# A change to a kernel

A Trainium2 kernel in Tile for eight cores. Each change is traced through the code before it is run; then its result is given, and at the end why.

## The inputs

From the reference program:

~~~python
kernel_name = 'mk_conv_attn_hybrid_d2_conv_nchw512_r4_4c7895'
~~~

The reference program's inputs, by name, type and shape, before any split over the cores:

~~~text
x: bfloat16 [4, 128, 16, 16]
L0_conv_wq: bfloat16 [16, 128]
L0_conv_bq: bfloat16 [16]
L0_conv_wk: bfloat16 [16, 128]
L0_conv_bk: bfloat16 [16]
L0_conv_wv: bfloat16 [128, 128]
L0_conv_bv: bfloat16 [128]
L0_conv_gamma: bfloat16 [1]
L1_attn_Wk: bfloat16 [128, 128]
L1_attn_Wq: bfloat16 [128, 128]
L1_attn_Wv: bfloat16 [128, 128]
L1_ffn_gate_w: bfloat16 [8, 128]
L1_ffn_w1: bfloat16 [8, 512, 128]
L1_ffn_b1: bfloat16 [8, 512]
L1_ffn_w2: bfloat16 [8, 128, 512]
L1_ffn_b2: bfloat16 [8, 128]
~~~

## The kernel

This version passes the check below.

~~~python
import numpy as np
import ml_dtypes
import concourse.bass as bass
import concourse.tile as tile
from concourse import mybir
from concourse.libnrt import (
    PhysicalAddress,
    get_dma_mask_from_physical,
    logical_to_physical_core_id,
)
F32 = mybir.dt.float32
BF = mybir.dt.bfloat16
ACT = mybir.ActivationFunctionType
ALU = mybir.AluOpType
AX = mybir.AxisListType
GROUPS = [list(range(8))]
SHIFT = 0.25
def input_shard_spec():
    img = ("core_a", "core_b")
    return {
        "x": (img, None, None, None),
        "L1_ffn_b1": (("core_a", "core_b", "hbm"), None),
        "L1_ffn_w1": (("core_a", "core_b", "hbm"), None, None),
        "L1_ffn_w2": (("core_a", "core_b", "hbm"), None, None),
    }
def _consts():
    bf = ml_dtypes.bfloat16
    ident = np.eye(128, dtype=np.float32).astype(bf)
    p = np.arange(128)
    wp = (p // 16) % 2
    masks = np.stack([wp == 0, wp == 1], axis=1).astype(np.float32)
    return ident, masks
def kernel(tc: tile.TileContext, ins: dict, outs: list) -> None:
    nc = tc.nc
    out = outs[0]
    ident_np, masks_np = _consts()
    ident_d = nc.inline_tensor(ident_np, name="c_ident")
    masks_d = nc.inline_tensor(masks_np, name="c_masks")
    xd = ins["x"][:, :, :, :].rearrange("b c h w -> (b c) (h w)")
    mm = nc.tensor.matmul
    E_ = mybir.EngineType
    with (
        tc.sbuf_pool(name="sb", bufs=1) as sb,
        tc.sbuf_pool(name="wk2", bufs=2) as sb2,
        tc.sbuf_pool(name="wk4", bufs=4) as sb4,
        tc.psum_pool(name="pa", bufs=4) as pa,
        tc.psum_pool(name="pb", bufs=2) as pb,
        tc.psum_pool(name="pc", bufs=1) as pc,
        tc.psum_pool(name="pd", bufs=1) as pd,
        tc.manual_schedule(engines={E_.PE, E_.DVE, E_.Activation, E_.Pool, E_.SP}),
    ):
        def T_(shape, dt, name):
            return sb.tile(shape, dt, name=name)
        wq = T_([16, 128], BF, "wq")
        wk = T_([16, 128], BF, "wk")
        bq = T_([16, 1], BF, "bq")
        x = T_([128, 256], BF, "x")
        ident = T_([128, 128], BF, "ident")
        hp_mask = T_([128, 2], F32, "hp_mask")
        w1n = T_([128, 4, 128], BF, "w1n")
        w2n = T_([128, 512], BF, "w2n")
        wvn = T_([128, 128], BF, "wvn")
        bvz = T_([128, 128], BF, "bvz")
        gam = T_([128, 1], BF, "gam")
        Wq = T_([128, 128], BF, "Wq")
        Wk = T_([128, 128], BF, "Wk")
        Wv = T_([128, 128], BF, "Wv")
        Wkm = T_([128, 2, 128], BF, "Wkm")
        gwn = T_([8, 128], BF, "gwn")
        b1 = T_([1, 512], BF, "b1")
        b1s = T_([1, 128], BF, "b1s")
        cen = T_([128, 128], BF, "cen")
        w1t = T_([128, 512], BF, "w1t")
        ident2 = T_([128, 128, 2], BF, "ident2")
        b2 = T_([128, 128], BF, "b2")
        combb = T_([128, 128], BF, "combb")
        ones = T_([128, 128], BF, "ones")
        eps = T_([128, 1], F32, "eps")
        wT = T_([128, 1024], BF, "wT")
        wall = T_([128, 8, 1024], BF, "wall")
        G = T_([128, 8, 128], BF, "G")
        va = T_([128, 2, 8, 17], BF, "va")
        xt1 = T_([128, 128], BF, "xt1")
        xt1o = T_([128, 128], BF, "xt1o")
        warm_n = [0]
        def warm(n, cols=512, pool=None, tag="d", tail=0):
            if not n:
                return
            warm_n[0] += 1
            w = (pool or pd).tile([128, 512], F32, name=f"warm{warm_n[0]}", tag=tag)
            for c in [cols] * n + [tail] * (tail > 0):
                mm(
                    w[:, 0:c],
                    lhsT=ones[:],
                    rhs=ones[:].unsqueeze(1).broadcast_to([128, 4, 128])[:, 0 : c // 128],
                    start=True,
                    stop=True,
                )
        def fill(n):
            for _ in range(n):
                mm(TO[:, 384:512], lhsT=ones[:], rhs=ones[:], start=True, stop=True, skip_group_check=True)
        nc.sync.dma_start(out=wq[:], in_=ins["L0_conv_wq"][:, :])
        nc.scalar.dma_start(out=wk[:], in_=ins["L0_conv_wk"][:, :])
        nc.gpsimd.dma_start(out=bq[:], in_=ins["L0_conv_bq"][:].unsqueeze(1))
        nc.sync.dma_start(out=x[:], in_=xd)
        nc.scalar.preload_act_table_set("natural_log_exp_and_others")
        nc.scalar.dma_start(out=ident[:], in_=ident_d[:, :])
        nc.sync.dma_start(out=wvn[:], in_=ins["L0_conv_wv"][:, :])
        nc.scalar.dma_start(out=w2n[:], in_=ins["L1_ffn_w2"][0, :, :])
        nc.sync.dma_start(out=w1n[:], in_=ins["L1_ffn_w1"][0, :, :].rearrange("(k p) d -> p k d", p=128))
        nc.vector.memset(ones[:], 1.0)
        nc.vector.memset(bvz[:], 0.0)
        nc.vector.memset(b1s[:], 1.0 / (128 * SHIFT))
        nc.vector.memset(eps[:], 1e-5)
        nc.vector.memset(b2[:], 0.0)
        nc.vector.memset(combb[:], 0.0)
        half = nc.vector.partition_id() % 2
        nc.gpsimd.dma_start(out=bvz[0:1, :], in_=ins["L0_conv_bv"][:].unsqueeze(0))
        nc.gpsimd.dma_start(out=gam[:], in_=ins["L0_conv_gamma"][:].unsqueeze(0).broadcast_to([128, 1]))
        nc.gpsimd.dma_start(out=hp_mask[:], in_=masks_d[:, :])
        nc.sync.dma_start(out=b1[:], in_=ins["L1_ffn_b1"][:, :])
        nc.sync.dma_start(out=Wk[:], in_=ins["L1_attn_Wk"][:, :])
        nc.sync.dma_start(out=Wq[:], in_=ins["L1_attn_Wq"][:, :])
        nc.sync.dma_start(out=Wv[:], in_=ins["L1_attn_Wv"][:, :])
        nc.sync.dma_start(out=gwn[:], in_=ins["L1_ffn_gate_w"][:, :])
        nc.sync.dma_start(out=b2[0:8, :], in_=ins["L1_ffn_b2"][:, :])
        warm(4, tail=384)
        m_ps = pa.tile([128, 256], F32, name="m_ps", tag="a")
        mm(m_ps[:, 0:128], lhsT=wq[:], rhs=wk[:], start=True, stop=True)
        M = T_([128, 128], BF, "M")
        nc.vector.tensor_copy(M[:], m_ps[:, 0:128])
        xp = x[:].rearrange("c (h g k) -> c k g h", h=16, g=4)
        xdup = T_([128, 4, 4, 2, 16], BF, "xdup")
        nc.vector.tensor_copy(xdup[:, :, :, 1, :], xp)
        u_ps = pa.tile([128, 1], F32, name="u_ps", tag="a")
        mm(u_ps[:], lhsT=wk[:], rhs=bq[:], start=True, stop=True)
        u = T_([128, 1], F32, "u")
        nc.scalar.copy(u[:], u_ps[:])
        warm(1)
        v_ps = [pb.tile([128, 2, 128], F32, name=f"v_ps{i}", tag="b") for i in range(2)]
        q_ps = pa.tile([128, 16, 2, 8], F32, name="q_ps", tag="a")
        mm(q_ps[:], lhsT=M[:], rhs=x[:].rearrange("c (h p w) -> c h p w", h=16, p=2), start=True, stop=True)
        qs = T_([128, 4, 2, 16], BF, "qs")
        nc.vector.tensor_scalar(
            qs[:].rearrange("c w a h -> c h a w"),
            q_ps[:, :, bass.ds(half, 1), :].rearrange("c h o (a w) -> c h (o a) w", a=2),
            u[:, 0:1],
            None,
            op0=ALU.add,
        )
        t_ps = pd.tile([128, 128], BF, name="t_ps", tag="d")
        wvT = T_([128, 128], BF, "wvT")
        nc.tensor.transpose(t_ps[:], wvn[:], ident[:])
        for i in range(2):
            mm(
                v_ps[i][:],
                lhsT=ones[:],
                rhs=bvz[:].unsqueeze(1).broadcast_to([128, 2, 128]),
                start=True,
                stop=True,
                skip_group_check=True,
            )
        nc.scalar.copy(wvT[:], t_ps[:])
        exch = tc.collective(replica_groups=GROUPS, shared_outs=[xt1o[:], wall[:]], sems=2)
        cc1 = exch.__enter__()
        nc.gpsimd.tensor_copy(xdup[:, :, :, 0, :], xp)
        nc.gpsimd.memset(va[:], 1.0)
        nc.gpsimd.tensor_scalar(cen[:], ident[:], -1.0 / 128, None, op0=ALU.add)
        nc.gpsimd.tensor_copy(ident2[:], ident[:].unsqueeze(2).broadcast_to([128, 128, 2]))
        xlp = T_([128, 2, 16, 4], BF, "xlp")
        nc.vector.tensor_copy(
            xlp[:].rearrange("c a v w -> c a w v"),
            x[:, bass.ds(half * 128, 128)].rearrange("c (a w v) -> c a w v", a=2, w=4),
        )
        A = T_([128, 4, 16, 4], BF, "A")
        E = [pa.tile([128, 2, 16, 4], F32, name=f"E{i}", tag="a") for i in range(2)]
        mg = T_([128, 2], F32, "mg")
        VT = T_([128, 2, 4, 128], BF, "VT")
        nc.vector.tensor_tensor(mg[:], hp_mask[:], gam[:].broadcast_to([128, 2]), op=ALU.mult)
        for i in range(2):
            for kg in range(4):
                for wi in range(4):
                    mm(
                        E[i][kg * 32 : kg * 32 + 32, :, :, wi],
                        lhsT=qs[:, wi].rearrange("c a h -> c (a h)"),
                        rhs=x[:, kg * 64 + i * 32 : kg * 64 + i * 32 + 32],
                        start=(wi == 0),
                        stop=True,
                        tile_position=(0, kg * 32),
                        skip_group_check=True,
                    )
        def emit_v(ki):
            mm(
                v_ps[ki // 2][:, ki % 2, :],
                lhsT=xdup[:, ki].rearrange("c g p h -> c (g p h)"),
                rhs=wvT[:],
                start=False,
                stop=True,
                skip_group_check=True,
            )
        mx = T_([128, 4, 4], BF, "mx")
        ex = T_([128, 4, 16, 4], BF, "ex")
        sm = T_([128, 4, 4], F32, "sm")
        rc = T_([128, 4, 4], BF, "rc")
        ki2 = [slice(2 * i, 2 * i + 2) for i in range(2)]
        emit_v(0)
        emit_v(1)
        for i in range(2):
            nc.vector.tensor_reduce(
                mx[:, ki2[i]], E[i][:].rearrange("p k v w -> p k w v"), axis=AX.X, op=ALU.max, negate=True
            )
        for i in range(2):
            mm(
                E[i][:],
                lhsT=ident[:],
                rhs=mx[:, ki2[i]].unsqueeze(2).broadcast_to([128, 2, 16, 4]),
                start=False,
                stop=True,
                skip_group_check=True,
            )
            nc.scalar.activation(ex[:, ki2[i]], E[i][:], ACT.Exp)
        emit_v(2)
        emit_v(3)
        nc.vector.tensor_scalar(VT[:, 0, 0:2], v_ps[0][:], mg[:, 0:1], None, op0=ALU.mult)
        for i in range(2):
            nc.vector.tensor_reduce(
                sm[:, ki2[i]], ex[:, ki2[i]].rearrange("p k v w -> p k w v"), axis=AX.X, op=ALU.add
            )
        for wh, i in ((0, 1), (1, 0), (1, 1)):
            nc.scalar.activation(VT[:, wh, ki2[i]], v_ps[i][:], ACT.Copy, scale=mg[:, wh : wh + 1])
        with nc.allow_low_precision(reason="softmax normaliser"):
            nc.vector.reciprocal(rc[:], sm[:])
        nc.vector.tensor_tensor(A[:], ex[:], rc[:].unsqueeze(2).broadcast_to([128, 4, 16, 4]), op=ALU.mult)
        TO = pc.tile([128, 512], F32, name="TO", tag="c")
        T = TO[:, 0:128]
        O01 = TO[:, 256:324].rearrange("n (h d) -> n h d", h=4)
        mm(T, lhsT=xlp[:].rearrange("c a v w -> c (a v w)"), rhs=ident[:], start=True, stop=True, skip_group_check=True)
        w1t_ps = pa.tile([128, 512], BF, name="w1t_ps", tag="a")
        w2t_ps = pa.tile([128, 512], BF, name="w2t_ps", tag="a")
        for k in range(4):
            nc.tensor.transpose(w1t_ps[:, k * 128 : k * 128 + 128], w1n[:, k, :], ident[:])
        warm(1)
        for k in range(4):
            nc.tensor.transpose(w2t_ps[:, k * 128 : k * 128 + 128], w2n[:, k * 128 : k * 128 + 128], ident[:])
        nc.scalar.copy(w1t[:], w1t_ps[:])
        for wh in range(2):
            for ki in range(4):
                mm(
                    TO[64 * wh : 64 * wh + 64, 0:128],
                    lhsT=A[:, ki].rearrange("p v w -> p (v w)"),
                    rhs=VT[:, wh, ki, :],
                    start=False,
                    stop=True,
                    tile_position=(0, 64 * wh),
                    skip_group_check=True,
                )
        w1c_ps = pb.tile([128, 512], F32, name="w1c_ps", tag="b")
        mm(w1c_ps[:], lhsT=cen[:], rhs=w1t[:], start=True, stop=True, skip_group_check=True)
        mm(w1c_ps[:], lhsT=b1s[:], rhs=b1[:], start=False, stop=True, skip_group_check=True)
        nc.gpsimd.memset(G[:], 0.0)
        nc.gpsimd.memset(Wkm[:], 0.0)
        for hp in range(2):
            nc.gpsimd.tensor_copy(
                Wkm[:, hp].rearrange("c (g p d) -> c g p d", g=4, p=2)[:, :, hp],
                Wk[:].rearrange("c (g p d) -> c g p d", g=4, p=2)[:, :, hp],
            )
        def ln_stats(src, n, name):
            st = T_([128, n, 6], F32, name + "_st")
            mv = T_([128, n, 2], F32, name + "_mv")
            for j in range(n):
                nc.vector.bn_stats(st[:, j, :], src[j])
            for j in range(n):
                nc.vector.bn_aggr(mv[:, j, :], st[:, j, :])
            return mv, ln_rstd(mv, n, name)
        def ln_rstd(mv, n, name):
            ln = T_([128, n], F32, name + "_ln")
            rs = T_([128, n], F32, name + "_rs")
            nc.scalar.activation(ln[:], mv[:, :, 1], ACT.Ln, bias=eps[:])
            nc.scalar.activation(rs[:], ln[:], ACT.Exp, scale=-0.5)
            return rs
        def ln_center(dst, src, mv, j):
            nc.vector.tensor_scalar(dst, src, mv[:, j, 0:1], None, op0=ALU.subtract)
        g_ps = pd.tile([128, 8], BF, name="g_ps", tag="d")
        nc.tensor.transpose(g_ps[:], gwn[:], ident[0:8, 0:8])
        warm(2, 512, pa, "a")
        mv1, rs1 = ln_stats([T], 1, "l1")
        xc1 = T_([128, 128], BF, "xc1")
        xn1 = T_([128, 128], BF, "xn1")
        xt1_ps = pd.tile([128, 128], BF, name="xt1_ps", tag="d")
        ln_center(xc1[:], T, mv1, 0)
        gwT = T_([128, 8], BF, "gwT")
        nc.scalar.copy(gwT[:], g_ps[:])
        nc.scalar.copy(wT[:, 0:512], w1c_ps[:])
        nc.scalar.copy(wT[:, 512:1024], w2t_ps[:])
        nc.vector.tensor_scalar(xn1[:], xc1[:], rs1[:, 0:1], None, op0=ALU.mult)
        fill(5)
        nc.tensor.transpose(xt1_ps[:], xn1[:], ident[:])
        fill(6)
        nc.vector.tensor_copy(xt1[:], xt1_ps[:])
        for arm in tc.SwitchCoreId([mybir.EngineType.Pool], n=128):
            me = arm.logical % 8
            a_, b_ = (logical_to_physical_core_id(arm.logical - me + r, arm.node_id_4) for r in (me, me ^ 1))
            dst = PhysicalAddress.from_phys(b_, node_id=arm.node_id_4)
            mask = get_dma_mask_from_physical(a_, b_)
            cc1.remote_dma(
                xt1o[:],
                xt1[:],
                remote_sem=cc1.sems[0],
                pid=dst.pnc,
                routing_id=dst.rid,
                dma_engine_mask=mask,
            )
            cc1.wait_inc(
                cc1.sems[0], bin(get_dma_mask_from_physical(b_, a_)).count("1"), acquire=[xt1o[:]]
            )
        inc = cc1.remote_dma_broadcast_einops(wall[:], wT[:], remote_sem=cc1.sems[1], repeat="R p f -> S p R f")
        cc1.wait_inc(cc1.sems[1], inc, acquire=[wall[:]])
        exch.__exit__(None, None, None)
        xch = [xt1, xt1o]
        kp = pa.tile([128, 2, 128], F32, name="kp", tag="a")
        for hp in range(2):
            mm(kp[:, hp], lhsT=Wkm[:, hp], rhs=xt1[:], start=True, stop=True, skip_group_check=True)
        q2 = T_([128, 2, 128], BF, "q2")
        kb = T_([128, 2, 128], BF, "kb")
        def emit_q(j):
            qp = pd.tile([128, 128], F32, name="qp", tag="d")
            mm(qp[:], lhsT=Wq[:], rhs=xch[j][:], start=True, stop=True)
            nc.scalar.copy(q2[:, j], qp[:])
        def emit_va(j):
            vp = pb.tile([128, 128], F32, name="vp", tag="b")
            mm(vp[:], lhsT=xch[j][:], rhs=Wv[:], start=True, stop=True)
            nc.scalar.copy(va[:, j, :, 0:16], vp[:].rearrange("m (h d) -> m h d", h=8))
        emit_q(0)
        nc.vector.tensor_copy(kb[:], kp[:])
        emit_va(0)
        S, D, ST, AT = [], [], {}, {}
        q2f = q2[:].rearrange("k j m -> k (j m)")
        def emit_S(g, j):
            r = slice(32 * g, 32 * g + 32)
            if j == 0:
                S.append(pa.tile([128, 2, 256], F32, name="S", tag="a"))
            for hp in range(2):
                mm(
                    S[g][:, hp, 126:255] if j else S[g][:, hp, 128:256],
                    lhsT=kb[r, hp, :],
                    rhs=q2f[r, 127:256] if j else q2f[r, 0:128],
                    start=(j == 0 and hp == 0),
                    stop=True,
                    tile_position=(32 * g, 0),
                    skip_group_check=True,
                )
        D2 = T_([128, 2, 128], BF, "D2")
        nm2 = T_([128, 2], F32, "nm2")
        def emit_mx(g, j):
            if j == 0:
                nc.vector.tensor_reduce(S[g][:, :, 255], S[g][:, :, 128:255], axis=AX.X, op=ALU.max)
                return
            n_ = nm2 if g == 2 else T_([128, 2], F32 if g < 3 else BF, f"nm{g}")
            nc.vector.tensor_reduce(
                n_[:],
                S[g][:, :, 126:256],
                axis=AX.X,
                op=ALU.max,
                negate=True,
            )
            if g == 3:
                nc.vector.tensor_scalar(D2[:, 1], ident[:], nm2[:, 1:2], None, op0=ALU.mult)
                d_ = T_([128, 128, 2], BF, f"D{g}")
                nc.vector.tensor_tensor(
                    d_[:], ident2[:], n_[:].unsqueeze(1).broadcast_to([128, 128, 2]), op=ALU.mult
                )
                D.append(d_[:].rearrange("p n h -> p h n"))
            else:
                d_ = D2 if g == 2 else T_([128, 2, 128], BF, f"D{g}")
                nc.gpsimd.tensor_tensor(d_[:, 0], ident[:], n_[:, 0:1].broadcast_to([128, 128]), op=ALU.mult)
                if g < 2:
                    nc.scalar.activation(d_[:, 1], ident[:], ACT.Copy, scale=n_[:, 1:2])
                D.append(d_[:])
        def emit_ST(g):
            r = slice(32 * g, 32 * g + 32)
            pool, tag = ((pb, "b"), (pb, "b"), (pa, "a"), (pd, "d"))[g]
            ST[g] = pool.tile([128, 2, 2, 128], F32, name="ST", tag=tag)
            for mt in range(2):
                mm(
                    ST[g][:, mt],
                    lhsT=q2[r, mt],
                    rhs=kb[r, :, :],
                    start=(mt == 0),
                    stop=True,
                    tile_position=(32 * g, 0),
                    skip_group_check=True,
                )
        fill(6)
        for g in range(4):
            emit_S(g, 0)
        fill(3)
        emit_q(1)
        fill(5)
        for g in range(3):
            emit_mx(g, 0)
        emit_S(0, 1)
        emit_S(1, 1)
        emit_va(1)
        emit_ST(0)
        emit_ST(3)
        emit_mx(0, 1)
        emit_S(2, 1)
        emit_mx(3, 0)
        emit_ST(1)
        emit_S(3, 1)
        emit_mx(1, 1)
        emit_mx(2, 1)
        emit_mx(3, 1)
        def emit_sh(g):
            mm(
                ST[g][:],
                lhsT=ones[:],
                rhs=D[g].unsqueeze(1).broadcast_to([128, 2, 2, 128]),
                start=False,
                stop=True,
                skip_group_check=True,
            )
            at_ = sb2.tile([128, 2, 2, 128], BF, name="AT", tag="AT")
            nc.scalar.activation(at_[:], ST[g][:], ACT.Exp, scale=0.25)
            AT[g] = at_
        def emit_O(g):
            O, h0 = (O01, 0) if g < 2 else (O23[:], 4)
            for hp in range(2):
                for mt in range(2):
                    mm(
                        O[:, 2 * g + hp - h0, :],
                        lhsT=AT[g][:, mt, hp, :],
                        rhs=va[:, mt, 2 * g + hp, :],
                        start=(mt == 0),
                        stop=(mt == 1),
                    )
        rec = T_([128, 8], F32, "rec")
        at = T_([128, 8, 16], F32, "at")
        t2 = T_([128, 128], F32, "t2")
        st2 = T_([128, 2, 6], F32, "st2")
        def emit_t2(i, O, h0, h1):
            cs = slice(16 * h0, 16 * h1)
            nc.vector.reciprocal(rec[:, h0:h1], O[:, :, 16])
            nc.vector.tensor_tensor(
                at[:, h0:h1],
                O[:, :, 0:16],
                rec[:, h0:h1].unsqueeze(2).broadcast_to([128, h1 - h0, 16]),
                op=ALU.mult,
            )
            nc.vector.tensor_tensor(t2[:, cs], at[:, h0:h1].rearrange("n h d -> n (h d)"), T[:, cs], op=ALU.add)
            nc.vector.bn_stats(st2[:, i, :], t2[:, cs])
        emit_ST(2)
        fill(2)
        emit_sh(0)
        emit_sh(1)
        fill(5)
        emit_sh(2)
        emit_O(0)
        emit_sh(3)
        emit_O(1)
        emit_t2(0, O01, 0, 4)
        O23 = pa.tile([128, 4, 17], F32, name="O23", tag="a")
        emit_O(2)
        warm(1, 512, pb, "b")
        emit_O(3)
        emit_t2(1, O23[:], 4, 8)
        warm(7, 512, pb, "b")
        mv2 = T_([128, 1, 2], F32, "mv2")
        nc.vector.bn_aggr(mv2[:, 0, :], st2[:])
        rs2 = ln_rstd(mv2, 1, "l2")
        nc.scalar.preload_act_table(ACT.Gelu)
        xc2 = T_([128, 128], BF, "xc2")
        xn2 = T_([128, 128], BF, "xn2")
        ln_center(xc2[:], t2[:], mv2, 0)
        nc.vector.tensor_scalar(xn2[:], xc2[:], rs2[:, 0:1], None, op0=ALU.mult)
        xt2_ps = pd.tile([128, 128], BF, name="xt2_ps", tag="d")
        nc.tensor.transpose(xt2_ps[:], xn2[:], ident[:])
        xt2 = T_([128, 128], BF, "xt2")
        xs2 = T_([128, 128], BF, "xs2")
        nc.vector.tensor_scalar(xs2[:], xt2_ps[:], SHIFT, None, op0=ALU.add)
        nc.vector.tensor_copy(xt2[:], xt2_ps[:])
        H = {}
        def emit_h(e):
            H[e] = pa.tile([128, 4, 128], F32, name="H", tag="a")
            for k in range(4):
                mm(
                    H[e][:, k, :],
                    lhsT=wall[:, e, k * 128 : k * 128 + 128],
                    rhs=xs2[:],
                    start=True,
                    stop=True,
                    skip_group_check=True,
                )
        hg = {}
        def emit_gelu(e, k0=0, k1=4):
            if e not in hg:
                hg[e] = sb4.tile([128, 4, 128], BF, name="hg", tag="hg")
            nc.scalar.activation(hg[e][:, k0:k1], H[e][:, k0:k1], ACT.Gelu)
        y = {}
        def emit_y(e):
            y[e] = (pd if e % 3 == 2 else pb).tile([128, 128], F32, name="y", tag="d" if e % 3 == 2 else "b")
            for k in range(4):
                mm(
                    y[e][:],
                    lhsT=hg[e][:, k, :],
                    rhs=wall[:, e, 512 + k * 128 : 512 + k * 128 + 128],
                    start=(k == 0),
                    stop=(k == 3),
                )
        acc = [t2, None]
        def emit_acc(e):
            last = e >= 4
            nxt = T_([128, 128], BF if last else F32, f"acc{e}")
            i = e % 2
            if acc[i] is None:
                nc.vector.tensor_scalar(nxt[:], y[e][:], comb[:, e : e + 1], None, op0=ALU.mult)
            else:
                nc.vector.scalar_tensor_tensor(
                    nxt[:], y[e][:], comb[:, e : e + 1], acc[i][:], op0=ALU.mult, op1=ALU.add
                )
            acc[i] = nxt
        emit_h(0)
        gl_ps = pd.tile([128, 8], F32, name="gl_ps", tag="d")
        mm(gl_ps[:], lhsT=xt2[:], rhs=gwT[:], start=True, stop=True)
        emit_gelu(0)
        emit_h(1)
        emit_h(2)
        emit_h(3)
        top = T_([128, 8], F32, "top")
        nc.vector.max(top[:], gl_ps[:])
        dv = T_([128, 1], F32, "dv")
        nc.vector.tensor_tensor(dv[:], top[:, 0:1], top[:, 1:2], op=ALU.subtract)
        th = T_([128, 1], F32, "th")
        nc.scalar.activation(th[:], dv[:], ACT.Tanh, scale=0.5)
        emit_gelu(1)
        hsel = T_([128, 8], F32, "hsel")
        nc.vector.tensor_scalar(hsel[:], gl_ps[:], top[:, 1:2], 0.5, op0=ALU.is_ge, op1=ALU.mult)
        sgn = T_([128, 8], F32, "sgn")
        nc.vector.scalar_tensor_tensor(sgn[:], gl_ps[:], top[:, 0:1], hsel[:], op0=ALU.is_equal, op1=ALU.subtract)
        comb = T_([128, 8], F32, "comb")
        nc.vector.scalar_tensor_tensor(comb[:], sgn[:], th[:, 0:1], hsel[:], op0=ALU.mult, op1=ALU.add)
        nc.gpsimd.tensor_copy(combb[:, 0:8], comb[:])
        c7 = T_([128, 128], BF, "c7")
        nc.gpsimd.tensor_copy(c7[:], comb[:, 7:8].broadcast_to([128, 128]))
        F = pc.tile([128, 512], F32, name="F", tag="c")
        f_ps, cb_ps, ct_ps = F[:, 0:128], F[:, 128:256], F[:, 256:384]
        combT = T_([128, 128], BF, "combT")
        cb = T_([128, 128], BF, "cb")
        hs = T_([128, 4, 128], BF, "hs")
        y6 = T_([128, 128], BF, "y6")
        def emit_hs(k0, k1):
            nc.vector.tensor_tensor(
                hs[:, k0:k1], hg[7][:, k0:k1], cb[:].unsqueeze(1).broadcast_to([128, k1 - k0, 128]), op=ALU.mult
            )
        def emit_f(k0, k1):
            for k in range(k0, k1):
                mm(
                    f_ps,
                    lhsT=wall[:, 7, 512 + k * 128 : 512 + k * 128 + 128],
                    rhs=hs[:, k, :],
                    start=False,
                    stop=True,
                    skip_group_check=True,
                )
        def emit_fT(src):
            mm(f_ps, lhsT=src, rhs=ident[:], start=False, stop=True, skip_group_check=True)
        emit_gelu(2)
        emit_y(0)
        emit_h(4)
        emit_acc(0)
        emit_gelu(3)
        emit_y(1)
        emit_h(5)
        emit_acc(1)
        emit_gelu(4)
        emit_y(2)
        mm(ct_ps, lhsT=combb[:], rhs=ident[:], start=True, stop=True, skip_group_check=True)
        mm(cb_ps, lhsT=c7[:], rhs=ident[:], start=True, stop=True, skip_group_check=True)
        emit_acc(2)
        nc.vector.tensor_copy(combT[:], ct_ps)
        nc.vector.tensor_copy(cb[:], cb_ps)
        emit_h(6)
        emit_gelu(5)
        emit_y(3)
        emit_acc(3)
        emit_h(7)
        emit_gelu(6)
        emit_y(4)
        emit_acc(4)
        emit_gelu(7, 0, 2)
        emit_y(5)
        emit_acc(5)
        mm(f_ps, lhsT=b2[:], rhs=combT[:], start=True, stop=True, skip_group_check=True)
        emit_gelu(7, 2, 4)
        emit_y(6)
        nc.scalar.activation(y6[:], y[6][:], ACT.Copy, scale=comb[:, 6:7])
        emit_hs(0, 2)
        emit_hs(2, 4)
        emit_fT(acc[0][:])
        emit_fT(acc[1][:])
        emit_f(0, 2)
        emit_fT(y6[:])
        emit_f(2, 4)
        fin = T_([128, 128], BF, "fin")
        nc.vector.tensor_copy(
            fin[:].rearrange("d (a w v) -> d a v w", a=2, w=4), f_ps.rearrange("d (a v w) -> d a v w", a=2, v=16)
        )
        with tc.collective(replica_groups=GROUPS, shared_outs=[G[:]], sems=1) as cc:
            for arm in tc.SwitchCoreId([mybir.EngineType.Pool], n=128):
                me = arm.logical % 8
                base = arm.logical - me
                def phys(rank):
                    return logical_to_physical_core_id(base + rank, arm.node_id_4)
                dst = PhysicalAddress.from_phys(phys(0), node_id=arm.node_id_4)
                mask = get_dma_mask_from_physical(phys(me), phys(0))
                for r in range(8):
                    if r == me:
                        cc.remote_dma(
                            G[:, r, :],
                            fin[:],
                            remote_sem=cc.sems[0],
                            pid=dst.pnc,
                            routing_id=dst.rid,
                            dma_engine_mask=mask,
                        )
                if me == 0:
                    total = sum(bin(get_dma_mask_from_physical(phys(r), phys(0))).count("1") for r in range(8))
                    cc.wait_inc(cc.sems[0], total, acquire=[G[:]])
        nc.sync.dma_start(
            out=out[:, :, :, :].rearrange("b c h w -> c b (h w)"),
            in_=G[:].rearrange("c (b s) t -> c b (s t)", b=4),
        )
~~~

## The check

Each version is built for the chip and then run in the instruction-level simulator with its race detector on. The run must end, and the outputs must be finite and agree with the reference within bounds. A version can fail by a data race, a semaphore race, a deadlock, NaN or inf, wrong values, a read of memory that it has not written, or a refusal by the build. The simulator fills memory that was never written with NaN and refuses most reads of bytes that still belong to an earlier tile. Tile gives a tile its slot at its first write; tiles of one tag take their slots in the order in which the code first writes them, while other ready work may be reordered; a deadlock over slots is found when the kernel is built.

## Change 1, to the kernel above

~~~diff
--- before.py
+++ after.py
@@ -1,5 +1,4 @@
 import numpy as np
-import ml_dtypes
 import concourse.bass as bass
 import concourse.tile as tile
 from concourse import mybir
@@ -23,19 +22,15 @@
         "L1_ffn_w1": (("core_a", "core_b", "hbm"), None, None),
         "L1_ffn_w2": (("core_a", "core_b", "hbm"), None, None),
     }
-def _consts():
-    bf = ml_dtypes.bfloat16
-    ident = np.eye(128, dtype=np.float32).astype(bf)
+def _masks():
     p = np.arange(128)
     wp = (p // 16) % 2
     masks = np.stack([wp == 0, wp == 1], axis=1).astype(np.float32)
-    return ident, masks
+    return masks
 def kernel(tc: tile.TileContext, ins: dict, outs: list) -> None:
     nc = tc.nc
     out = outs[0]
-    ident_np, masks_np = _consts()
-    ident_d = nc.inline_tensor(ident_np, name="c_ident")
-    masks_d = nc.inline_tensor(masks_np, name="c_masks")
+    masks_d = nc.inline_tensor(_masks(), name="c_masks")
     xd = ins["x"][:, :, :, :].rearrange("b c h w -> (b c) (h w)")
     mm = nc.tensor.matmul
     E_ = mybir.EngineType
@@ -54,6 +49,8 @@
         wq = T_([16, 128], BF, "wq")
         wk = T_([16, 128], BF, "wk")
         bq = T_([16, 1], BF, "bq")
+        bqf = T_([16, 1], F32, "bqf")
+        wqkT = T_([128, 2, 32], BF, "wqkT")
         x = T_([128, 256], BF, "x")
         ident = T_([128, 128], BF, "ident")
         hp_mask = T_([128, 2], F32, "hp_mask")
@@ -101,15 +98,25 @@
                 mm(TO[:, 384:512], lhsT=ones[:], rhs=ones[:], start=True, stop=True, skip_group_check=True)
         nc.sync.dma_start(out=wq[:], in_=ins["L0_conv_wq"][:, :])
         nc.scalar.dma_start(out=wk[:], in_=ins["L0_conv_wk"][:, :])
+        nc.vector.memset(ones[:], 1.0)
+        nc.vector.memset(ident[:], 0.0)
+        nc.gpsimd.affine_select(
+            out=ident[:],
+            in_=ident[:],
+            compare_op=ALU.not_equal,
+            fill=1.0,
+            base=0,
+            pattern=[[-1, 128]],
+            channel_multiplier=1,
+        )
         nc.gpsimd.dma_start(out=bq[:], in_=ins["L0_conv_bq"][:].unsqueeze(1))
         nc.sync.dma_start(out=x[:], in_=xd)
         nc.scalar.preload_act_table_set("natural_log_exp_and_others")
-        nc.scalar.dma_start(out=ident[:], in_=ident_d[:, :])
         nc.sync.dma_start(out=wvn[:], in_=ins["L0_conv_wv"][:, :])
         nc.scalar.dma_start(out=w2n[:], in_=ins["L1_ffn_w2"][0, :, :])
         nc.sync.dma_start(out=w1n[:], in_=ins["L1_ffn_w1"][0, :, :].rearrange("(k p) d -> p k d", p=128))
-        nc.vector.memset(ones[:], 1.0)
         nc.vector.memset(bvz[:], 0.0)
+        nc.vector.memset(wqkT[:], 0.0)
         nc.vector.memset(b1s[:], 1.0 / (128 * SHIFT))
         nc.vector.memset(eps[:], 1e-5)
         nc.vector.memset(b2[:], 0.0)
@@ -125,29 +132,30 @@
         nc.sync.dma_start(out=gwn[:], in_=ins["L1_ffn_gate_w"][:, :])
         nc.sync.dma_start(out=b2[0:8, :], in_=ins["L1_ffn_b2"][:, :])
         warm(4, tail=384)
-        m_ps = pa.tile([128, 256], F32, name="m_ps", tag="a")
-        mm(m_ps[:, 0:128], lhsT=wq[:], rhs=wk[:], start=True, stop=True)
-        M = T_([128, 128], BF, "M")
-        nc.vector.tensor_copy(M[:], m_ps[:, 0:128])
+        w_ps = pa.tile([128, 2, 32], F32, name="w_ps", tag="a")
+        mm(w_ps[:, 0, 0:16], lhsT=wq[:], rhs=ident[0:16, 0:16], start=True, stop=True, skip_group_check=True)
+        mm(w_ps[:, 1, 0:16], lhsT=wk[:], rhs=ident[0:16, 0:16], start=True, stop=True, skip_group_check=True)
+        nc.vector.tensor_copy(wqkT[:, :, 0:16], w_ps[:, :, 0:16])
+        warm(1, tail=128)
         xp = x[:].rearrange("c (h g k) -> c k g h", h=16, g=4)
         xdup = T_([128, 4, 4, 2, 16], BF, "xdup")
         nc.vector.tensor_copy(xdup[:, :, :, 1, :], xp)
-        u_ps = pa.tile([128, 1], F32, name="u_ps", tag="a")
-        mm(u_ps[:], lhsT=wk[:], rhs=bq[:], start=True, stop=True)
-        u = T_([128, 1], F32, "u")
-        nc.scalar.copy(u[:], u_ps[:])
-        warm(1)
         v_ps = [pb.tile([128, 2, 128], F32, name=f"v_ps{i}", tag="b") for i in range(2)]
-        q_ps = pa.tile([128, 16, 2, 8], F32, name="q_ps", tag="a")
-        mm(q_ps[:], lhsT=M[:], rhs=x[:].rearrange("c (h p w) -> c h p w", h=16, p=2), start=True, stop=True)
-        qs = T_([128, 4, 2, 16], BF, "qs")
+        qk_ps = pa.tile([128, 256], F32, name="qk_ps", tag="a")
+        mm(qk_ps[0:64, :], lhsT=wqkT[:].rearrange("c j o -> c (j o)"), rhs=x[:], start=True, stop=True)
+        qs = T_([16, 4, 2, 16], BF, "qs")
+        ks = T_([16, 256], BF, "ks")
         nc.vector.tensor_scalar(
             qs[:].rearrange("c w a h -> c h a w"),
-            q_ps[:, :, bass.ds(half, 1), :].rearrange("c h o (a w) -> c h (o a) w", a=2),
-            u[:, 0:1],
+            qk_ps[0:16, :].rearrange("c (h p w) -> c h p w", h=16, p=2)[:, :, bass.ds(half, 1), :].rearrange(
+                "c h o (a w) -> c h (o a) w", a=2
+            ),
+            bqf[:, 0:1],
             None,
             op0=ALU.add,
         )
+        nc.scalar.copy(bqf[:], bq[:])
+        nc.scalar.copy(ks[:], qk_ps[32:48, :])
         t_ps = pd.tile([128, 128], BF, name="t_ps", tag="d")
         wvT = T_([128, 128], BF, "wvT")
         nc.tensor.transpose(t_ps[:], wvn[:], ident[:])
@@ -183,7 +191,7 @@
                     mm(
                         E[i][kg * 32 : kg * 32 + 32, :, :, wi],
                         lhsT=qs[:, wi].rearrange("c a h -> c (a h)"),
-                        rhs=x[:, kg * 64 + i * 32 : kg * 64 + i * 32 + 32],
+                        rhs=ks[:, kg * 64 + i * 32 : kg * 64 + i * 32 + 32],
                         start=(wi == 0),
                         stop=True,
                         tile_position=(0, kg * 32),
~~~

### Trace

1. The diff, hunk by hunk.
- Imports: `ml_dtypes` goes; `_consts` becomes `_masks`; `c_ident` and `ident_d` go.
- New SBUF tiles: `bqf` [16,1] F32 and `wqkT` [128,2,32] BF.
- `ident`: the DMA from `ident_d` becomes a vector memset of 0.0 plus a Pool `affine_select`; `memset(ones)` moves up; `memset(wqkT)` is added.
- `m_ps`, `M`, `u_ps`, `u`, `q_ps` and a bare `warm(1)` go. In come `w_ps` (tag "a"), `warm(1, tail=128)` and `qk_ps` (tag "a"), with `qs` now [16,4,2,16] and `ks` [16,256].
- The `qs` tensor_scalar now takes its scalar from `bqf[:, 0:1]`. After it come `nc.scalar.copy(bqf[:], bq[:])` and `nc.scalar.copy(ks[:], qk_ps[32:48, :])`.
- The E matmuls: rhs is `ks` in place of `x`.

2. Names removed. `ml_dtypes` was used only in `_consts`. `ident_d` fed only the removed DMA. `M`, `u` and `q_ps` have no reader left in the printed lines. `masks_d` is still defined from `_masks()` and keeps its float32 values.

3. `ident`. Does the select build an identity? The affine value is base + channel_multiplier·p − j = p − j. Where `not_equal` holds, the input 0.0 is kept; where p = j, `fill=1.0` is written. That gives 1 on the diagonal. The input was written by `nc.vector.memset(ident[:], 0.0)` earlier in the code, so the Pool read follows a vector write with a tracked dependency. Both operands are SBUF, so the rule that GpSimd cannot reach PSUM is not touched. The later readers, such as `nc.tensor.transpose(t_ps[:], wvn[:], ident[:])`, come after it in the code.

4. `w_ps`. The matmul `lhsT=wq[:]` is [16,128] and rhs is `ident[0:16, 0:16]`, so K = 16, M = 128, N = 16, and the output is wqᵔ in columns 0 to 15. The second lands in `w_ps[:, 1, 0:16]`, columns 32 to 47 of the same bank. Its `start=True` clears the bank's written bits, yet the first group's data must survive. The Trainium skill's PSUM page says that such a clear affects bits and not data, and nothing accumulates here later, so both blocks stand. The copy reads only `w_ps[:, :, 0:16]`, never the unwritten columns 16 to 31. The rest of `wqkT` holds zero from its memset, which precedes the copy.

5. `qk_ps`. lhsT is `wqkT` viewed [128,64], rhs is `x` [128,256], and the output is [64,256] fp32, 1 KiB, inside one bank. Rows 0 to 15 hold q, rows 32 to 47 hold k, and rows 16 to 31 and 48 to 63 are zero. `qk_ps[0:16, :]` and `qk_ps[32:48, :]` start at quadrant boundaries. The ScalarE copy reads partitions 32 to 47 and writes 0 to 15, 256 columns on both sides.

6. Slots of tag "a", four buffers. Old order of first writes: m_ps, u_ps, q_ps, E0, then E1 in m_ps's slot. New order: w_ps, qk_ps, E0, E1, one each. The next tile, `w1t_ps`, takes w_ps's slot, whose last reader is the copy into `wqkT`, long before. `w2t_ps` takes qk_ps's slot, whose readers are the `qs` and `ks` instructions. No circular wait arises. Tag "d" loses one plain warm and gains `warm(1, tail=128)`, which writes `w[:, 0:512]` and then `w[:, 0:128]`; the rhs slices are 4 and 1 blocks, so the shapes agree.

7. `qs` shapes. `qk_ps[0:16, :]` viewed `c h p w` is [16,16,2,8]; slicing p by `bass.ds(half, 1)` gives [16,16,1,8]; the rearrange gives [16,16,2,4]. The destination `c h a w` of `qs` is [16,16,2,4]. These match. The single tensor input is PSUM, and the scalar is a [16,1] fp32 SBUF pointer on the same partitions.

8. Who writes `bqf` before that read? The name is created by `bqf = T_([16, 1], F32, "bqf")`, which writes nothing. `nc.gpsimd.dma_start(out=bq[:], ...)` writes `bq`, not `bqf`. No memset names it. The only write in the printed code is `nc.scalar.copy(bqf[:], bq[:])`. That line stands after the tensor_scalar that reads `bqf[:, 0:1]`.

9. Could the scalar engine's copy run early and save it, since it is on another queue and its input `bq` arrives early? Tile derives dependencies from the order in which the code issues accesses. At the tensor_scalar there is no earlier writer of `bqf`, so no read-after-write edge exists. When the copy is issued afterwards, it is a write after a read of the same bytes, so it must wait for the vector instruction to finish. The tracked order therefore fixes the read before the write on every schedule. This is not a race; the order is enforced, and it is the wrong one.

10. What the read finds. The pool gives a slot at the first write, and at the read there has been none, so the tile has no written contents: the bytes are NaN fill. `sb` has bufs=1 and every name in it has its own space, so no earlier tile lends finite data. Had the read been let through, NaN would spread into `qs`, then E, the max, the softmax and T. The read itself comes first.

11. The remaining place: the E matmuls. `qs[:, wi]` viewed [16,32] and `ks[:, kg*64 + i*32 : +32]` contract over 16 partitions. For kg = 0, i = 0 the columns are 0 to 31; for kg = 1, i = 1, 96 to 127; for kg = 3, i = 1, 224 to 255, the last of 256. Output is 32 rows at kg·32, matching `tile_position=(0, kg * 32)`, with row position 0 because both operands start at partition 0. Row bounds hold, and `ks` is written by its copy before these reads.

12. The algebra without the fault. Formerly the score was xᵀ wkᵀ(wq x + bq). Now (wq x + bq) is multiplied by wk x, which is the same sum. The missing key bias was absent before too, so the meaning is kept, with rounding moved from M to q and k.

13. Weighing. The slots, shapes, identity and PSUM groups close. One fault remains and is certain on every schedule: the `qs` tensor_scalar reads `bqf[:, 0:1]` ahead of its sole writer in code order. It is forecast to be met as a read of memory that was never written, before any NaN reaches an output; a refusal while building over the unplaced tile is the less likely form.

Verdict before the run: it reads memory that it has not written, or goes out of bounds (chance of passing: 3 in 100).

### Result

The version read memory that it had not written, or went out of bounds.

~~~text
concourse.bass_interp.WorkerFailure: Worker process crashed during simulation: 1 (exit code 1), 2 (exit code 1), 3 (exit code 1), 4 (exit code 1), 5 (exit code 1), 6 (exit code 1), 7 (exit code 1), 8 (exit code 1)
Worker 1 raised RuntimeError: Attempt to read data for sbuf tensor bqf_120 (id: 9) accessed memory that's uninitialized
(The other workers' errors are in this exception's `raised`, and on stderr.)
~~~

## Trying a fix

Steps 8 to 10 of the trace found this fault. The message's `bqf_120` is the tile `bqf`, read as `bqf[:, 0:1]` by the `qs` tensor_scalar before `nc.scalar.copy(bqf[:], bq[:])` is issued. The repair must issue that copy first.

~~~diff
--- before.py
+++ after.py
@@ -146,4 +146,5 @@
         qs = T_([16, 4, 2, 16], BF, "qs")
         ks = T_([16, 256], BF, "ks")
+        nc.scalar.copy(bqf[:], bq[:])
         nc.vector.tensor_scalar(
             qs[:].rearrange("c w a h -> c h a w"),
@@ -155,5 +156,4 @@
             op0=ALU.add,
         )
-        nc.scalar.copy(bqf[:], bq[:])
         nc.scalar.copy(ks[:], qk_ps[32:48, :])
         t_ps = pd.tile([128, 128], BF, name="t_ps", tag="d")
~~~

The copy now precedes the tensor_scalar in code order, so the vector read waits for the scalar write, and the copy itself waits only for the DMA into `bq`. No tile or slot is added. What remains is what the first fault could hide: the ScalarE copy from partitions 32 to 47 into 0 to 15, the `affine_select` identity, and the changed rounding of q and k. Shapes and slots close, so a pass is likely. Chance of passing: 88 in 100.

The patched version passed the check.

The pass confirms that issuing the copy into `bqf` ahead of its reader is enough; the patched version was not run on a chip. The patch cures the fault and gives up no part of the change. It orders the copy only before the read that needs it. Any place after the DMA into `bq` and before the tensor_scalar would serve as well, such as right after `warm(4, tail=384)`.

## Why change 1 failed

The deciding rule is that dependencies follow the order in which the code issues accesses, so a tile's write has to be issued before its first read; an idle engine does not change that. The run of the patched version, which moves only that copy, bears it out.

A chip would be harmed as well (not run): with the read ordered first, the query bias would be whatever SBUF held there, and `qs` would be wrong. The replaced code had `nc.scalar.copy(u[:], u_ps[:])` ahead of the read of `u[:, 0:1]`, which protected it.

The trace in hindsight. The cause was reached before the run, and the forecast kind of failure, a read of unwritten memory, was the one that came.

In step 4, "the output is wqᵔ" has a garbled superscript: the output is the transpose of `wq`, [128,16], and the step's reasoning holds. In step 6, "`w1t_ps`, takes w_ps's slot", like the same claim for `w2t_ps`, is unsupported rather than shown false: it assumes that slots are reused in order, which the printed lines do not settle. The other counts hold: 256 fp32 are 1 KiB in each of the 64 partitions of `qk_ps`, and the last `ks` slice is 224 to 255.

The patched version's pass settles the open doubts on the `affine_select`, the two groups in `w_ps`, the shapes of `qs` and the slots, as far as the simulator goes.

To carry over. When a change introduces a new tile as an operand, find the line that writes that very name and check that it stands before the first read in code order; a copy on another engine placed later does not run ahead of the read.
